# A change to a kernel

A Trainium2 kernel in raw Bass. Each change is traced through the code before it is run; then its result is given, and at the end why.

## The inputs

From the reference program:

~~~python
kernel_name = 'mk_cond_seq_d2_seqx_r4_830f2a'
~~~

The reference program's inputs, by name, type and shape:

~~~text
x: float32 [8, 512, 256]
cond_256: float32 [8, 64]
L0_cond_attn_gamma_w: float32 [256, 64]
L0_cond_attn_beta_w: float32 [256, 64]
L0_cond_W_q: float32 [256, 256]
L0_cond_W_k: float32 [256, 256]
L0_cond_W_v: float32 [256, 256]
L0_cond_W_o: float32 [256, 256]
L0_cond_attn_alpha_w: float32 [256, 64]
L0_cond_ffn_gamma_w: float32 [256, 64]
L0_cond_ffn_beta_w: float32 [256, 64]
L0_cond_gate_w: float32 [1024, 256]
L0_cond_hidden_w: float32 [1024, 256]
L0_cond_out_w: float32 [256, 1024]
L0_cond_out_b: float32 [256]
L0_cond_ffn_alpha_w: float32 [256, 64]
L1_cond_norm_w: float32 [256, 64]
L1_cond_up_w: float32 [2048, 256]
L1_cond_down_w: float32 [256, 1024]
~~~

## The kernel

This version passes the check below. Parts that the changes do not touch are left out, as marked.

~~~python
from contextlib import ExitStack
import concourse.bass as bass
from concourse import mybir
F32 = mybir.dt.float32
F32R = mybir.dt.float32r
F16 = mybir.dt.float16
BF16 = mybir.dt.bfloat16
ALU = mybir.AluOpType
ACT = mybir.ActivationFunctionType
AX_X = mybir.AxisListType.X
P = 128
EPS = 1e-6
QUANT_EPS = 1e-5
ROUND = 12582912.0
def build(nc, x, cond, w, out):
    B, S, D = x.shape
    C = cond.shape[1]
    F = w["gate_w"].shape[0]
# ... lines 19 to 21 left out
    KD = D // P
    KF = F // P
# ... lines 24 to 30 left out
    NCH = 2 * KF
# ... lines 32 to 34 left out
    T_XT1, T_H1, T_HH1, T_HL1 = 3, 4, 5, 5
# ... lines 36 to 41 left out
    T_OT = T_PV + STEPS + 2
    T_OP = (T_OT + 3, T_OT + 4)
    T_SQ2, T_XN2, T_XT2, T_H2, T_HH2, T_HL2 = [T_OT + n for n in (6, 7, 8, 9, 10, 10)]
    T_GH = [T_OT + 13 + n - (n > 5) for n in range(NCH)]
    T_DOWN = [t + 2 for t in T_GH]
# ... lines 47 to 52 left out
    assert T_DOWN[-1] + 1 < 3 * STEPS
# ... lines 54 to 57 left out
    NSC = 5
# ... lines 59 to 65 left out
    with ExitStack() as ctx:
# ... lines 67 to 80 left out
        wout = [sb(f"wout{i}", [P, KF, D], F32R) for i in range(2)]
        wdown = sb("wdown", [P, KF, D], BF16)
# ... lines 83 to 91 left out
        cur = sb("cur", [P, 2, NSC * KD])
# ... lines 93 to 97 left out
        xr = sb("xr", [P, TT, D])
        x1 = sb("x1", [P, TT, D])
        al = sb("al", [P, 3 * D])
        arow = al[0:B, :]
        obrow = xr[0:B, 0, :]
        xn = sb("xn", [P, TT, D])
        stat = sb("stat", [P, 2, 3, TT])
        h32 = sb("h32", [P, KD, S])
# ... lines 106 to 123 left out
        xt = [t[:, :, :].rearrange("p n t -> p (n t)") for t in (th, ug)]
        xn_flat = xn[:, :, :].rearrange("p t d -> p (t d)")
        rest = xt + [xn_flat[:, 0:S], xn_flat[:, S:2 * S]]
# ... lines 127 to 133 left out
        x1_flat = x1[:, :, :].rearrange("p t d -> p (t d)")
# ... lines 135 to 156 left out
        raw_gh = p32_flat[:, 0:2 * KF * D].rearrange("p (n i) -> p n i", i=D)
        raw_out = p32_flat[:, 2 * KF * D:2 * KF * D + KD * F].rearrange("p (n i) -> p n i", i=F)
        core = ps("core", [P, 4, 512])
        smb = [core[:, n, :] for n in range(2)]
        stb = [core[:, 2 + n, :] for n in range(2)]
        core_flat = core[:, :, :].rearrange("p a b -> p (a b)")
        pvb = ps("pvb", [P, 512])
        gen = [ps(f"gen{i}", [P, 512]) for i in range(3)]
        xt_bank = gen[1][:, 0:KD * P]
        down_bank = gen[1][:, D:2 * D]
        qt_bank = pvb[:, :].bitcast(BF16)
        XT_BANK, QK_BANK, V_BANK, OT_BANK, OP_BANK = (2, 0), (0, 1, 1, 2), (0, 2), (0, 1), (1, 2)
        Y_BANK = 2
        wbank = gen + [pvb]
        first_bank = [smb[0], pvb, smb[1], stb[0], stb[1], smb[0], pvb, smb[1], stb[0], pvb, gen[1], gen[0], gen[2]]
        up_bank = smb
        tern_bank = [smb[n].bitcast(BF16) for n in range(2)]
        def two_banks(b, pair):
            return (0, 2) if b == B - 1 else pair
        def gh_bank(b, n):
            return gen[0] if b == B - 1 else gen[n % 2]
        qkv_bank = [smb[1], stb[0], stb[1]]
        names = """past raw_gate_load raw_hidden_load raw_out_load raw_up0_load raw_up1_load raw_down_load raw_qk_load raw_v_load raw_o_load cond_load cond2_load ob_load ident_set consts_set cond_t cond_tc cw_t cw_tc cw2_t cw2_tc
        tab_mm tab_copy tab2_mm tab2_copy stack_first first_qh first_qm first_kh first_km first_kl qkv_t qkv_hi qkv_lo row_mm row_copy row_ob alpha_stored kones
        wt_t wt_hi wt_lo cur_set cur2_set
        xa_load xr_load al_load sq1 ms1 rs1 xn1 xt1 h32_1 hh1 hl1
# ... lines 183 to 189 stand in the diff
        sq3 ms3 rs3 xn3 xt3 h32_3 hh3 hl3 g_mm v2_mm gelu hmul amax qscale q32_ qi_ q_t q_tc d_mm final
        """.split()
        s = {n: sem(n) for n in names}
        def need(eng, name, per, b, k):
            v = b * per + k
            if isinstance(v, int) and (v <= 0 or b >= B):
                return
            eng.wait_ge(s[name], v)
        def ring(b, m):
            return (b * STEPS + m) % NP_BUF
        def past(eng, b):
            if not isinstance(b, int):
                eng.sem_inc(s["past"], 1)
        def run_pipeline(eng, iteration):
            for i in range(-1, B + 1):
                iteration(i, i >= 1, 0 <= i < B, i + 1 < B)
        def ahead(i, z, z_first, z_later):
            b = 0 if (i, z) == (-1, z_first) else i + 2 if z == z_later else B
            return [b] if b < B else []
        def timeline(i, prev, here, prep):
            there = (prep, here, prev)
            def at(z, t):
                return [i + 1 - t // STEPS] if t % STEPS == z and there[t // STEPS] else []
# ... lines 213 to 222 left out
            def at(lag):
                n = step - lag
                return [(n // TT, n % TT)] if 0 <= n < B * TT else []
# ... lines 226 to 236 left out
        def groups(raw, rows, kchunks, dst):
            tiles = [(r, k) for k in range(kchunks) for r in range(rows)]
            return [([raw(r, k) for r, k in tiles[4 * g:4 * g + 4]],
                     [t[:, :, :].rearrange("p k n -> p (k n)")[:, 512 * g:512 * g + 512] for t in dst])
                    for g in range(len(tiles) // 4)]
# ... lines 242 to 244 left out
        WG = (groups(cols(raw_o), KD, KD, wo)
              + groups(cols(raw_gh), 2 * KF, KD, wgh)
              + groups(cols(raw_out), KD, KF, wout))
        assert len(first_bank) == len(WG)
        WG_UP = groups(lambda r, k: raw_up[r // KF][:, r % KF, k * P:(k + 1) * P], 2 * KF, KD, wup)
# ... lines 250 to 265 left out
        def _(sp):
            def need_sp(name, per, b, k):
                need(sp, name, per, b, k)
                past(sp, b)
# ... lines 270 to 274 left out
            for i, n in enumerate(("gate", "hidden")):
                sp.dma_start(raw_gh[:, KF * i:KF * i + KF, :], w[f"{n}_w"].rearrange("(r p) i -> p r i", p=P)).then_inc(s[f"raw_{n}_load"], 16)
# ... lines 277 to 279 left out
            sp.dma_start(obrow[:, :], w["out_b"].rearrange("(o d) -> o d", o=1).broadcast_to([B, D])).then_inc(s["ob_load"], 16)
            def stack(b, tile):
                for n in range(2):
                    need_sp(f"parts{n}_st", 16 * KD, b, 16 * (tile + 1))
                pieces = ((0, GROUP, "stack_first"), (GROUP, HT, "stack0_ld")) if tile == 0 else ((0, HT, "stack1_ld"),)
                for h0, h1, name in pieces:
                    need_sp("st_mm", 2 * STEPS, b - 1, 4 * (tile * HT + h1))
# ... lines 287 to 310 left out
            def v_load(b, tile):
                need_sp("v_st", 16, b, 16)
                need_sp("pv_mm", NG * KT, b - 1, NG * KT // 2 * (tile + 1))
# ... lines 314 to 316 left out
            def shift(b, g):
                n0, n1 = g * GROUP * TT, (g + 1) * GROUP * TT
                need_sp("shift_c", 4 * NG, b, 4 * (g + 1))
                sp.dma_start(shift_d[bass.ds(b, 1), :, n0:n1, :].rearrange("o n m t -> m (o n) t"), shift3[:, :, :]).then_inc(s["shift_st"], 16)
                need_sp("shift_st", 16 * (H // GROUP), b, 16 * (g + 1))
                need_sp("st_mm", 2 * STEPS, b - 1, 4 * GROUP * (g + 1))
                sp.dma_start(qst[KROWS:KROWS + NPART, g * GROUP:(g + 1) * GROUP, :],
                             shift_d[bass.ds(b, 1), :, n0:n1, :].rearrange("o n (h j) t -> (o n) h (j t)", h=GROUP)).then_inc(s["shift_ld"], 16)
            def store_parts(b, j):
                need_sp("qk_l", 2 * KD, b, j + 1)
                sp.dma_start(parts_d[bass.ds(b, 1), j % 2, :, (j // 2) * P:(j // 2 + 1) * P, :].rearrange("o n p t -> p (o n) t"),
                             qk3[:, j % 2, :, :]).then_inc(s[f"parts{j % 2}_st"], 16)
            def load_xa(b):
                need_sp("sq1", TT, b, 0)
                need_sp("xn1", TT, b, 0)
                sp.dma_start(xa[:, :, :], rows_of(x, b)).then_inc(s["xa_load"], 16)
            def load_xr(b):
                need_sp("x1_", 2, b, 0)
                if b == 0:
                    sp.wait_ge(s["row_ob"], 1)
                sp.dma_start(xr[:, :, :], rows_of(x, b)).then_inc(s["xr_load"], 16)
            def store_x2(b):
                need_sp("x2_", 2, b, 2)
                sp.dma_start(rows_of(x2_d, b), x1[:, :, :]).then_inc(s["x2_st"], 16)
            def iteration(i, prev, here, prep):
                last, nxt = i - 1, i + 1
                if i == B - 1:
                    sp.wait_ge(s["v_mm"], TT // 2 * B)
                    sp.dma_start(raw_down.rearrange("p (r i) -> p r i", i=F), w["down_w"].rearrange("(r p) i -> p r i", p=P)).then_inc(s["raw_down_load"], 16)
# ... lines 346 to 352 stand in the diff
                    sp.dma_start(al[:, :], alpha_d[bass.ds(last, 1), :].broadcast_to([P, 3 * D])).then_inc(s["al_load"], 16)
                if here:
                    v_load(i, 1)
                    shift(i, 1)
                    load_xr(i)
                if i + 2 < B:
                    load_xa(i + 2)
                if prep and i != -1:
                    store_parts(nxt, 0)
                    store_parts(nxt, 1)
                if i == -1:
                    first_stack()
                if here:
                    shift(i, 2)
                if prep:
                    if i != -1:
                        stack(nxt, 0)
                    store_parts(nxt, 2)
                    store_parts(nxt, 3)
                if here:
                    shift(i, 3)
                if prep:
                    need_sp("v_h", TT // 2, nxt, TT // 2)
# ... lines 376 to 400 left out
            def load_tile(b, t):
                if t == 0:
                    sp.wait_ge(s["x2_st"], 16 * (b + 1))
                need_sp("xn3", TT, b, t + 1 - TT)
# ... lines 405 to 407 left out
            def first_half(at):
# ... lines 409 to 411 left out
                for b, t in at(L_DOWN):
                    need_sp("final", TT, b, t + 1)
                    sp.dma_start(tile_of(out, b, t), x1_b[:, t, :]).then_inc(s[f"out_st{t}"], 16)
            def second_half(at):
                for b, t in at(0):
                    if b == 0 and t == 0:
                        sp.wait_ge(s["pv_mm"], NG * KT * B)
                    need_sp("final", TT, b, t + 1 - TT)
# ... lines 420 to 425 left out
        def _(pool):
# ... lines 427 to 435 left out
            pool.wait_ge(s["consts_set"], 3)
            def rstd(b, i):
                need(pool, f"sq{i}", TT, b, TT)
                past(pool, b)
                st = stat[:, i % 2]
                pool.tensor_scalar(st[:, 1, :], st[:, 0, :], 1.0 / D, EPS, ALU.mult, ALU.add).then_inc(s[f"ms{i}"], 1)
                need(pool, f"ms{i}", 1, b, 1)
                pool.tensor_tensor(st[:, 2, :], st[:, 1, :], half_pow[:, :], ALU.pow).then_inc(s[f"rs{i}"], 1)
            def h_lo(b, i, h):
                for k in range(1 if (b, i) == (0, 1) else KD):
                    need(pool, f"hh{i}", KD, b, k + 1)
                    pool.tensor_tensor(h[1][:, k, :], h32[:, k, :], h[0][:, k, :].bitcast(F32), ALU.subtract).then_inc(s[f"hl{i}"], 1)
            def qk_parts(b, j):
                need(pool, "qk_m", 2 * KD, b, j + 1)
                if b == 0 and j >= 2:
                    pool.wait_ge(s[f"parts{j % 2}_st"], 16)
                if (b, j) == (0, 2):
                    pool.wait_ge(s["first_kl"], 1)
                if (b, j) != (0, 1):
                    pool.tensor_tensor(qk3[:, j % 2, 2, :], rest[j], qk3[:, j % 2, 1, :], ALU.subtract).then_inc(s["qk_l"], 2 if (b, j) == (0, 2) else 1)
            def bias(b):
# ... lines 457 to 465 stand in the diff
                for t in range(TT):
                    pool.tensor_scalar(xn[:, t, :], xa[:, t, :], stat[:, 1, 2, t:t + 1], None, ALU.mult).then_inc(s["xn1"], 1)
            def a_low(b, n):
                need(pool, "ah", NCH, b, n + 1)
                need(pool, "y_mm", NCH, b, n - 1)
                pool.tensor_tensor(a2[1][:, n % 2, :], a32[:, n % 2, :], a2[0][:, n % 2, :].bitcast(F32), ALU.subtract).then_inc(s["a_lo"], 1)
            def iteration(i, *there):
                at, stream = timeline(i, *there)
                for z in range(STEPS):
                    for b in at(z, T_SQ2):
                        rstd(b, 2)
                    for n, t in enumerate(T_GH):
                        for b in at(z, t + 1):
                            if b != B - 1:
                                a_low(b, n)
                    for b in ahead(i, z, Z_SQ0, Z_SQ1[-1]):
                        rstd(b, 1)
                    for b in ahead(i, z, Z_XN0, Z_XN1):
                        if b > 0:
                            first_norm(b)
                    for b in at(z, T_HL1):
                        h_lo(b, 1, hp)
                    for b in at(z, T_HL2):
                        h_lo(b, 2, hs)
                    for j, t in enumerate(T_QK):
                        for b in at(z, t + 2):
                            qk_parts(b, j)
                    if isinstance(i, int) and i == -1 and z == T_V[1] + 3:
# ... lines 494 to 499 stand in the diff
                        for b in at(z, T_DOWN[KF * (c + 1) - 1] + 1):
                            second_residual(b, c)
                    for n, t in enumerate(T_GH):
                        for b in at(z, t):
                            if b == B - 1:
                                a_low(b, n)
                    run_between(i, z, first_half, second_half)
            def rstd_b(b, t):
                need(pool, "sq3", TT, b, t + 1)
                past(pool, b)
                pool.tensor_scalar(stat[:, 1, 1, t:t + 1], stat[:, 1, 0, t:t + 1], 1.0 / D, EPS, ALU.mult, ALU.add).then_inc(s["ms3"], 1)
                need(pool, "ms3", TT, b, t + 1)
                pool.tensor_tensor(stat[:, 1, 2, t:t + 1], stat[:, 1, 1, t:t + 1], half_pow[:, 0:1], ALU.pow).then_inc(s["rs3"], 1)
            def h_lo_b(b, t):
                need(pool, "hh3", TT, b, t + 1)
                a = slice(t * P, (t + 1) * P)
                pool.tensor_tensor(hp[1][:, :, a], h32_b[:, :, a], hp[0][:, :, a].bitcast(F32), ALU.subtract).then_inc(s["hl3"], 1)
            def integers(b, t):
                if b == 0 and t == 0:
                    pool.wait_ge(s["up_t"], len(WG_UP))
                need(pool, "q32_", TT, b, t + 1)
                need(pool, "q_t", TT, b, t - 1)
                past(pool, b)
                pool.tensor_scalar(qi[t % 2], q32[t % 2], -ROUND, 1.0, ALU.add, ALU.mult).then_inc(s["qi_"], 1)
# ... lines 524 to 528 left out
            def second_half(at):
                for b, t in at(L_Q):
                    integers(b, t)
            run_pipeline(pool, iteration)
            run_after(first_half, second_half)
        @block.scalar
        def _(act):
            def split_hi(gs, t_sem, hi_sem, banks, g0=0, g1=None):
                for g in range(g0, len(gs) if g1 is None else g1):
                    act.wait_ge(s[t_sem], g + 1)
                    act.copy(gs[g][1][0], banks[g % len(banks)][:, :]).then_inc(s[hi_sem], 1)
            act.dma_start(xa[:, :, :], rows_of(x, 0)).then_inc(s["xa_load"], 16)
            for i, n in enumerate(("W_q", "W_k", "W_v")):
                act.dma_start(raw_qkv[:, KD * i:KD * i + KD, :], w[n].rearrange("(r p) i -> p r i", p=P)).then_inc(s["raw_v_load" if n == "W_v" else "raw_qk_load"], 16)
            def other_tables():
                act.wait_ge(s["cw2_t"], 1)
                act.copy(x1_flat[0:C, 0:(NSC - NFIRST) * D], core_flat[0:C, 2 * S:2 * S + (NSC - NFIRST) * D]).then_inc(s["cw2_tc"], 1)
                act.copy(cwT_rows, pvb[0:C, :]).then_inc(s["cw2_tc"], 1)
            def squares(b, i, src, t0=0, t1=TT):
                for t in range(t0, t1):
                    act.activation(xn[:, t, :], src[:, t, :], ACT.Square, accum_out=stat[:, i % 2, 0, t:t + 1]).then_inc(s[f"sq{i}"], 1)
            def xnorm_rest(b):
# ... lines 551 to 556 stand in the diff
                    act.copy(h[0][:, k, :], h32[:, k, :]).then_inc(s[f"hh{i}"], 1)
            def exp(b, m):
                for k in range(2):
                    need(act, "st_mm", 2 * STEPS, b, 2 * m + k + 1)
                    if k == 0:
                        need(act, "pv_mm", NG * KT, b, (m - NP_BUF) // 2 + 1)
                    act.activation(p32[:, ring(b, m), k * S:(k + 1) * S], stb[k], ACT.Exp, scale=SCALE).then_inc(s["exp_"], 1)
            def o_out(b, g):
                need(act, "pv_mm", NG * KT, b, KT * (g + 1))
                need(act, "o_tr", NG, b, g)
                act.copy(oraw[:, :], pvb[:, :]).then_inc(s["o_raw"], 1)
            def tanh(b, n):
                need(act, "gh_mm", NCH, b, n + 1)
                if n == 0:
                    need(act, "qk_l", 2 * KD, b + 2, 2)
                need(act, "u_", NCH, b, n - 1)
                act.activation(th[:, n % 2, :], gh_bank(b, n)[:, 0:HALF], ACT.Tanh, scale=0.5).then_inc(s["tanh_"], 1)
            def a_high(b, n):
                need(act, "a_", NCH, b, n + 1)
                need(act, "y_mm", NCH, b, n - 1)
                act.copy(a2[0][:, n % 2, :], a32[:, n % 2, :]).then_inc(s["ah"], 1)
            def qk_high(b, j):
# ... lines 579 to 583 left out
                act.copy(qk3[:, j % 2, 0, :], gen[QK_BANK[j]][:, :]).then_inc(s["qk_h"], 1)
            def v_high(b, j):
                need(act, "v_mm", TT // 2, b, j + 1)
                need(act, "v_st", 16, b, 0)
                act.copy(v3[:, 2 * j:2 * j + 2, :, 0:DH], gen[V_BANK[j]][:, :].rearrange("p (t h d) -> p t h d", t=2, h=H)).then_inc(s["v_h"], 1)
            def qk_middle(b, j):
# ... lines 590 to 593 left out
                act.copy(qk3[:, j % 2, 1, :], rest[j]).then_inc(s["qk_m"], 1)
# ... lines 595 to 600 left out
            def o_high(b):
                need(act, "gh_mm", NCH, b, 0)
                for k in range(KD):
                    need(act, "o_t", KD, b, k + 1)
                    act.copy(hs[0][:, k, :], gen[two_banks(b, OT_BANK)[k]][:, :]).then_inc(s["oh"], 1)
            def iteration(i, *there):
                at, stream = timeline(i, *there)
                for z in range(STEPS):
                    for b, m in stream(z, T_PV + 1):
                        if m % (2 * KT) == 2 * KT - 1:
                            o_out(b, m // (2 * KT))
                    for b in at(z, T_XN2 + 1):
                        xnorm_rest(b)
                    for j, t in enumerate(T_QK):
                        for b in at(z, t + 1):
                            qk_high(b, j)
                    for j, t in enumerate(T_V):
                        for b in at(z, t + 1):
                            v_high(b, j)
                    for n, t in enumerate(T_GH):
                        for b in at(z, t + 1):
                            if b != B - 1:
                                tanh(b, n)
                    for b, m in stream(z, T_ST):
                        exp(b, m)
                    for j, t in enumerate(T_QK):
                        for b in at(z, t + 2):
# ... lines 628 to 633 stand in the diff
                        need(act, "v_mm", TT // 2, b, 0)
                        h_hi(b, 1, hp)
                        if b == 0:
                            split_hi(WG_QKV, "qkv_t", "qkv_hi", qkv_bank, 1, 3)
                    if i == -1 and z in W_HI:
                        split_hi(WG, "wt_t", "wt_hi", first_bank, *W_HI[z])
                    if i == -1 and z == T_QK[1] + 2:
                        act.wait_ge(s["first_kh"], 16)
                        first_rows(act, kst, 1, K_PARTS, 0)
                        act.wait_ge(s["first_km"], 16)
                        first_rows(act, kst, 1, K_PARTS, 1)
                    if i == -1 and z == Z_REST + 1:
                        other_tables()
                    for b in at(z, T_SQ2):
                        need(act, "x1_", 2, b, 2)
                        need(act, "xt1", KD, b + 2, KD)
                        squares(b, 2, x1)
                    for b in at(z, T_HH2):
                        h_hi(b, 2, hs)
                    for n, t in enumerate(T_GH):
                        for b in at(z, t + 1):
                            if b != B - 1:
                                a_high(b, n)
                    for t in range(TT):
                        for b in ahead(i, z, Z_SQ0, Z_SQ1[t]):
                            need(act, "xa_load", 16, b, 16)
                            need(act, "qk_l", 2 * KD, b, 0)
                            need(act, "xt2", KD, b - 3, KD)
# ... lines 662 to 671 left out
            def split_up(n):
                act.wait_ge(s["up_t"], n + 1)
                act.copy(WG_UP[UP_ORDER[n]][1][0], up_bank[n % 2]).then_inc(s["up_hi"], 1)
            def first_half(at):
                for b, t in at(L_HH3):
# ... lines 677 to 681 left out
                    act.copy(hp[0][:, :, a], h32_b[:, :, a]).then_inc(s["hh3"], 1)
# ... lines 683 to 703 left out
        def _(dve):
            dve.wait_ge(s["cond_t"], 1)
            dve.tensor_copy(condT[:, :], gen[0][0:C, 0:B]).then_inc(s["cond_tc"], 1)
# ... lines 707 to 709 left out
            def first_tables():
                dve.wait_ge(s["tab_mm"], 1)
                dve.tensor_copy(table[:, 0:nf, :].rearrange("p n b -> p (n b)"), gen[1][:, 0:nf * B]).then_inc(s["tab_copy"], 1)
                dve.wait_ge(s["tab_copy"], 1)
                dve.tensor_copy(cur[:, 0, 0:nf].unsqueeze(2), table[:, 0:nf, bass.ds(0, 1)]).then_inc(s["cur_set"], 1)
            def other_tables():
                dve.wait_ge(s["tab2_mm"], 1)
                dve.tensor_copy(table[:, nf:nt - KD, :].rearrange("p n b -> p (n b)"), gen[1][:, 0:(nt - KD - nf) * B]).then_inc(s["tab2_copy"], 1)
                dve.tensor_scalar(table[:, nt - KD:nt, :].rearrange("p n b -> p (n b)"), gen[1][:, (nt - KD - nf) * B:(nt - nf) * B], 1.0, None, ALU.add).then_inc(s["tab2_copy"], 1)
                dve.wait_ge(s["row_mm"], 1)
                dve.tensor_copy(arow[:, 0:2 * D], gen[0][0:B, :]).then_inc(s["row_copy"], 1)
                dve.wait_ge(s["row_copy"], 1)
                dve.wait_ge(s["ob_load"], 16)
                dve.tensor_tensor(arow[:, 2 * D:3 * D], arow[:, D:2 * D], obrow[:, :], ALU.mult).then_inc(s["row_ob"], 1)
# ... lines 724 to 728 left out
            def xnorm(b, i, src, n):
                need(dve, f"rs{i}", 1, b, 1)
                for t in range(n):
                    dve.tensor_scalar(xn[:, t, :], src[:, t, :], stat[:, i % 2, 2, t:t + 1], None, ALU.mult).then_inc(s[f"xn{i}"], 1)
            def affine(b, i, gamma, beta, c):
                for k in range(KD):
                    need(dve, f"xt{i}", KD, b, k + 1)
                    scale = cur[:, c, gamma * KD + k:gamma * KD + k + 1]
                    if beta is None:
                        dve.tensor_scalar(h32[:, k, :], gen[XT_BANK[k]][:, :], scale, None, ALU.mult).then_inc(s[f"h32_{i}"], 1)
                    else:
                        dve.tensor_scalar(h32[:, k, :], gen[XT_BANK[k]][:, :], scale, cur[:, c, beta * KD + k:beta * KD + k + 1],
                                          ALU.mult, ALU.add).then_inc(s[f"h32_{i}"], 1)
            def tiles(t):
                return t.rearrange("p (t d) -> p t d", t=2)
            def scaled(name, to, src, col):
                dve.tensor_tensor(tiles(to), tiles(src[:, :]),
                                  al[:, col:col + D].unsqueeze(1).broadcast_to([P, 2, D]), ALU.mult).then_inc(s[name], 1)
            def maxima(b, n):
                need(dve, "smax_mm", 2 * STEPS, b, n + 1)
                dve.tensor_reduce(negmax[:, n // TT, n % TT:n % TT + 1], smb[n % 2], AX_X, ALU.max, negate=True).then_inc(s["smax"], 1)
            def shift_parts(b, g):
                turned = smb[0][0:GROUP * TT, 0:P]
                need(dve, "shift_t", NG, b, g + 1)
                need(dve, "shift_st", 16 * NG, b, 16 * g)
                dve.tensor_copy(shift3[:, 0, :], turned).then_inc(s["shift_c"], 1)
                need(dve, "shift_c", 4 * NG, b, 4 * g + 1)
                dve.tensor_tensor(shift32[:, :], turned, shift3[:, 0, :], ALU.subtract).then_inc(s["shift_c"], 1)
                need(dve, "shift_c", 4 * NG, b, 4 * g + 2)
                dve.tensor_copy(shift3[:, 1, :], shift32[:, :]).then_inc(s["shift_c"], 1)
                need(dve, "shift_c", 4 * NG, b, 4 * g + 3)
                dve.tensor_tensor(shift3[:, 2, :], shift32[:, :], shift3[:, 1, :], ALU.subtract).then_inc(s["shift_c"], 1)
            def heads_out(b, g):
                need(dve, "o_tr", NG, b, g + 1)
                need(dve, "o_norm", NG, b, g)
                pv = pvb[:, :].rearrange("p (q h w) -> p q h w", q=TT, w=VW)
                dve.reciprocal(orec[:, :, :].unsqueeze(3), pv[:, :, :, DH:DH + 1]).then_inc(s["o_rec"], 1)
                need(dve, "o_rec", NG, b, g + 1)
                if g == 0:
                    need(dve, "o_t", KD, b, 0)
                dve.tensor_tensor(o[:, :, g * GROUP * DH:(g + 1) * GROUP * DH].rearrange("p q (h d) -> p q h d", d=DH), pv[:, :, :, 0:DH],
# ... lines 770 to 775 stand in the diff
                    dve.tensor_tensor(qk3[:, 1, 2, :], rest[1], qk3[:, 1, 1, :], ALU.subtract).then_inc(s["first_kl"], 1)
            def o_low(b):
                for k in range(KD):
                    need(dve, "oh", KD, b, k + 1)
                    dve.tensor_tensor(hs[1][:, k, :], gen[two_banks(b, OT_BANK)[k]][:, :], hs[0][:, k, :].bitcast(F32), ALU.subtract).then_inc(s["ol"], 1)
# ... lines 781 to 793 stand in the diff
                                         in1=gh_bank(b, n)[:, 0:HALF], op0=ALU.add, op1=ALU.mult).then_inc(s["u_"], 1)
                need(dve, "u_", NCH, b, n + 1)
                need(dve, "a_lo", NCH, b, n - 1)
                dve.scalar_tensor_tensor(out=a32[:, n % 2, :], in0=ug[:, n % 2, :], scalar=0.5,
                                         in1=gh_bank(b, n)[:, HALF:2 * HALF], op0=ALU.mult, op1=ALU.mult).then_inc(s["a_"], 1)
            def second_scaling(b, c):
                need(dve, "y_mm", NCH, b, KF * (c + 1))
                scaled("yt", h32[:, c, :], gen[Y_BANK], D)
            def ternary_weights(step):
                if step == 0:
                    dve.wait_ge(s["raw_down_load"], 16)
                    dve.tensor_reduce(wabs[:, :], raw_down, AX_X, ALU.add, apply_absolute_value=True).then_inc(s["wsum"], 1)
                if step == 2:
                    dve.wait_ge(s["wsum_mm"], 1)
                    dve.tensor_scalar(wmean[:, :], smb[1][:, 0:1], 1.0 / (D * F), QUANT_EPS, ALU.mult, ALU.max).then_inc(s["wq_"], 1)
                    dve.wait_ge(s["wq_"], 1)
                    dve.reciprocal(winv[:, :], wmean[:, :]).then_inc(s["wq_"], 1)
                    dve.wait_ge(s["wq_"], 2)
                    dve.tensor_scalar(raw_down, raw_down, winv[:, 0:1], 1.0, ALU.mult, ALU.min).then_inc(s["wq_"], 1)
                if step == 3:
                    dve.wait_ge(s["wq_"], 3)
                    dve.tensor_scalar(raw_down, raw_down, -1.0, ROUND, ALU.max, ALU.add).then_inc(s["wq_"], 1)
                if step == 4:
                    dve.wait_ge(s["wq_"], 4)
                    dve.wait_ge(s["xt2"], KD * (B - 1))
                    dve.wait_ge(s["qk_l"], 2 * KD * B)
                    dve.tensor_scalar(tern, raw_down, ROUND, None, ALU.subtract).then_inc(s["tern"], 1)
                if step >= 5:
                    n = step - 5
                    dve.wait_ge(s["tern_t_"], n + 1)
                    dve.tensor_copy(wdown[:, n * KF // 2:(n + 1) * KF // 2, :].rearrange("p k n -> p (k n)"), tern_bank[n]).then_inc(s["tern_c"], 1)
            def split_up(n):
                hi, lo = WG_UP[UP_ORDER[n]][1]
                dve.wait_ge(s["up_hi"], n + 1)
                dve.tensor_tensor(lo, up_bank[n % 2], hi.bitcast(F32), ALU.subtract).then_inc(s["up_lo"], 1)
            def iteration(i, *there):
                at, stream = timeline(i, *there)
                for z in range(STEPS):
                    for b in at(z, T_DOWN[KF - 1] + 1):
                        second_scaling(b, 0)
                    for b, m in stream(z, T_PV + 2):
                        if m % (2 * KT) == 2 * KT - 1:
                            heads_out(b, m // (2 * KT))
                    for g, t in enumerate(T_TURN):
                        for b in at(z, t):
                            shift_parts(b, g)
                    for b, m in stream(z, T_MAX):
                        maxima(b, 2 * m)
                    for n, t in enumerate(T_GH):
                        for b in at(z, t + 1):
                            if b != B - 1:
                                swiglu(b, n)
                    for b, m in stream(z, T_MAX):
# ... lines 847 to 854 stand in the diff
                            split_lo(WG_QKV, "qkv_hi", "qkv_lo", qkv_bank, 0, 1)
                            first_tables()
                        else:
                            if b == 1:
# ... lines 859 to 867 stand in the diff
                            split_lo(WG_QKV, "qkv_hi", "qkv_lo", qkv_bank, 1, 3)
                    for c in range(2):
                        for b in at(z, T_OP[c] + 1):
                            first_residual(b, c)
                    for b in at(z, T_H2):
                        need(dve, "cur2_set", 1, b, 1)
                        need(dve, "hl1", KD, b + 2, KD)
                        affine(b, 2, 2, 3, 1)
                    for b in at(z, T_OT + 1):
                        o_low(b)
                    for j, t in enumerate(T_QK):
                        for b in at(z, t + 1):
                            qk_rest(b, j)
                    for b in at(z, T_XN2):
                        xnorm(b, 2, x1, TT // 2)
                        dve.tensor_copy(cur[:, 1, :].unsqueeze(2), table[:, :, bass.ds(b, 1)]).then_inc(s["cur2_set"], 1)
                    if i == -1 and z in W_LO:
                        split_lo(WG, "wt_hi", "wt_lo", first_bank, *W_LO[z])
                    if i == B - 1 and z in Z_TERN:
                        ternary_weights(Z_TERN.index(z))
                    for n, t in enumerate(T_GH):
# ... lines 889 to 895 left out
            def norm_b(b, t):
                if t == 0:
                    need(dve, "h32_3", KD * TT, b, 0)
                    dve.tensor_copy(cur[:, 0, :].unsqueeze(2), table[:, :, bass.ds(b, 1)]).then_inc(s["cur_set"], 1)
                need(dve, "rs3", TT, b, t + 1)
                dve.tensor_scalar(xn_b[:, t, :], xa[:, t, :], stat[:, 1, 2, t:t + 1], None, ALU.mult).then_inc(s["xn3"], 1)
            def scale_b(b, t):
# ... lines 903 to 906 left out
                if t == 0:
                    need(dve, "cur_set", 1, b, B + 1)
                for k in range(KD):
                    dve.tensor_scalar(h32_b[:, k, t * P:(t + 1) * P], xt_bank[:, k * P:(k + 1) * P], cur[:, 0, 4 * KD + k:4 * KD + k + 1],
                                      None, ALU.mult).then_inc(s["h32_3"], 1)
            def h_mul(b, t, c):
                need(dve, "gelu", 2 * TT, b, 2 * t + c + 1)
                need(dve, "v2_mm", 2 * TT, b, 2 * t + c + 1)
                dve.tensor_tensor(hb[t % 2][:, c * S:(c + 1) * S], stb[c], ge[:, c, :], ALU.mult).then_inc(s["hmul"], 1)
            def quantise(b, t):
# ... lines 917 to 920 left out
                dve.tensor_scalar(q[1], q[0], QUANT_EPS, 1.0 / 127.0, ALU.max, ALU.mult).then_inc(s["qscale"], 1)
                need(dve, "qscale", 3 * TT, b, 3 * t + 1)
                dve.reciprocal(q[2], q[1]).then_inc(s["qscale"], 1)
                dve.tensor_scalar(q[3], q[1], wmean[:, 0:1], None, ALU.mult).then_inc(s["qscale"], 1)
                need(dve, "qscale", 3 * TT, b, 3 * t + 3)
                need(dve, "qi_", TT, b, t - 1)
                dve.tensor_scalar(q32[t % 2], hb[t % 2], q[2], ROUND, ALU.mult, ALU.add).then_inc(s["q32_"], 1)
# ... lines 928 to 931 left out
            def finish(b, t):
# ... lines 933 to 935 left out
                dve.scalar_tensor_tensor(out=x1_b[:, t, :], in0=down_bank, scalar=qs[:, t, 3:4],
                                         in1=xr_b[:, t, :], op0=ALU.mult, op1=ALU.add).then_inc(s["final"], 1)
# ... lines 938 to 956 left out
        def _(pe):
# ... lines 958 to 964 left out
            pe.transpose(gen[0][0:C, 0:B], condr[:, :], ident[0:B, 0:B]).then_inc(s["cond_t"], 1)
# ... lines 966 to 980 left out
            for i in range(NFIRST):
                for k in range(KD):
                    n = i * KD + k
                    last = pe.matmul(gen[1][:, n * B:(n + 1) * B], cwT_first[:, i, k * P:(k + 1) * P], condT[:, :], start=True, stop=True)
            last.then_inc(s["tab_mm"], 1)
            def other_tables(step):
# ... lines 987 to 996 left out
                else:
                    pe.wait_ge(s["cw2_tc"], 2)
                    for i in range(NSC - NFIRST):
                        for k in range(KD):
                            n = i * KD + k
                            last = pe.matmul(gen[1][:, n * B:(n + 1) * B], cwT_rest[:, i, k * P:(k + 1) * P], condT[:, :], start=True, stop=True)
                    last.then_inc(s["tab2_mm"], 1)
                    pe.matmul(gen[0][0:B, :], condT[:, :], cwT_rows, start=True, stop=True).then_inc(s["row_mm"], 1)
# ... lines 1005 to 1024 left out
            def norm_t(b, i):
                need(pe, f"xn{i}", TT, b, TT)
                for k in range(KD):
                    for t in range(TT):
                        last = pe.transpose(gen[XT_BANK[k]][:, t * P:(t + 1) * P], xn[:, t, k * P:(k + 1) * P], ident[:, :])
                    last.then_inc(s[f"xt{i}"], 1)
# ... lines 1031 to 1065 left out
                need(pe, "o_raw", NG, b, g + 1)
                for q in range(TT):
                    last = pe.transpose(pvb[:, q * P:(q + 1) * P], oraw[:, q * P:(q + 1) * P], ident[:, :])
                last.then_inc(s["o_tr"], 1)
            def project_qk(b, j):
                if j == 0:
                    need(pe, "hl1", KD, b, KD)
                if b == 0 and j < 2:
                    pe.wait_ge(s["qkv_lo"], 2 + j)
                for name, per, other, k in ((), (("xt_", 2, b - 2, 1),), (("qk_r", 2 * KD, b, 2),), (("h32_2", KD, b - 2, 1), ("xt_", 2, b - 2, 2)))[j]:
                    need(pe, name, per, other, k)
                col0 = ((j % 2) * KD + j // 2) * P
                exact(gen[QK_BANK[j]][:, :], [(col(wqkv, k, col0, P), col(hp, k, 0, S)) for k in range(KD)]).then_inc(s["qk_mm"], 1)
            def project_v(b, j):
                if j == 0:
                    need(pe, "h32_2", KD, b - 2, 2)
                need(pe, "qk_r", 2 * KD, b, (1, 2 * KD)[j])
                for t in range(2):
                    last = exact(gen[V_BANK[j]][:, t * D:(t + 1) * D],
                                 [(col(hp, k, (2 * j + t) * P, P), col(wqkv, k, 2 * D, D)) for k in range(KD)])
                last.then_inc(s["v_mm"], 1)
            def turn_o(b):
# ... lines 1088 to 1093 stand in the diff
                    last.then_inc(s["o_t"], 1)
            def project_o(b, c):
                if c == 0:
                    need(pe, "ol", KD, b, KD)
                if c == 1:
                    need(pe, "yt", 2, b, 0)
                    need(pe, "h32_1", KD, b + 2, 1)
                for t in range(2):
                    last = exact(gen[two_banks(b, OP_BANK)[c]][:, t * D:(t + 1) * D],
                                 [(col(oT, k, (2 * c + t) * P, P), col(wo, k, 0, D)) for k in range(KD)])
                last.then_inc(s["oproj"], 1)
            def gate_hidden(b, n):
                c, j = n // KF, n % KF
                if n == 0:
                    need(pe, "hl2", KD, b, KD)
                    need(pe, "v_h", TT // 2, b + 2, 1)
                need(pe, "a_", NCH, b, n if b == B - 1 else n - 1)
                for k2 in range(2):
                    last = exact(gh_bank(b, n)[:, k2 * HALF:(k2 + 1) * HALF],
                                 [(col(wgh, k, k2 * F + j * P, P), col(hs, k, c * HALF, HALF)) for k in range(KD)])
                last.then_inc(s["gh_mm"], 1)
            def swiglu_down(b, n):
                c, j = n // KF, n % KF
                if n == 0:
                    need(pe, "v_h", TT // 2, b + 2, 2)
                if n == KF:
                    need(pe, "yt", 2, b, 1)
                need(pe, "ah", NCH, b, n + 1)
                need(pe, "a_lo", NCH, b, n + 1)
                for t in range(2):
                    last = exact(gen[Y_BANK][:, t * D:(t + 1) * D],
                                 [([p[:, n % 2, t * P:(t + 1) * P] for p in a2], [p[:, j, :] for p in wout])],
                                 start=(j == 0 and t == 0), stop=(j == KF - 1), skip_group_check=True)
                last.then_inc(s["y_mm"], 1)
            def ternary_weights(step):
# ... lines 1129 to 1132 left out
                if step >= 5:
# ... lines 1134 to 1136 left out
                    for j in range(KF // 2):
                        for r in range(KD):
                            a = r * F + (n * KF // 2 + j) * P
# ... lines 1140 to 1156 left out
            def iteration(i, *there):
                at, stream = timeline(i, *there)
                for z in range(STEPS):
# ... lines 1160 to 1183 left out
                    for b in at(z, T_XT1):
                        need(pe, "v_h", TT // 2, b, 0)
                        need(pe, "yt", 2, b - 3, 2)
                        need(pe, "ol", KD, b - 2, 1)
# ... lines 1188 to 1191 left out
                    for c in range(2):
                        for b in at(z, T_OP[c]):
# ... lines 1194 to 1210 left out
                    for n, t in enumerate(T_DOWN):
# ... lines 1212 to 1238 left out
            def q_transpose(b, t):
# ... lines 1240 to 1243 left out
                for j in range(KF):
                    last = pe.transpose(qt_bank[:, j * P:(j + 1) * P], qi[t % 2][:, j * P:(j + 1) * P], ident_bf[:, :])
                last.then_inc(s["q_t"], 1)
            def down(b, t):
# ... lines 1248 to 1250 left out
                for j in range(KF):
                    last = pe.matmul(down_bank, qT[t % 2][:, j * P:(j + 1) * P], wdown[:, j, :], start=(j == 0), stop=(j == KF - 1))
# ... lines 1253 to 1286 left out
~~~

## The check

Each version is built for the chip and then run in the instruction-level simulator with its race detector on. The run must end, and the outputs must be finite and agree with the reference within bounds. A version can fail by a data race, a semaphore race, a deadlock, NaN or inf, wrong values, a read of memory that it has not written, or a refusal by the build. The simulator fills memory that was never written with NaN and refuses most reads of bytes that still belong to an earlier tile.

## Change 1, to the kernel above

~~~diff
--- before.py
+++ after.py
@@ -183,7 +183,7 @@
         qk_mm qk_h qk_r qk_m qk_l v_mm v_h parts0_st parts1_st v_st stack0_ld stack1_ld v0_ld v1_ld
         smax_mm smax shift_t shift_c shift_st shift_ld
         st_mm exp_ pv_mm o_raw o_tr o_rec o_norm
-        o_t oh ol oproj xt_ x1_ x1b sq2 ms2 rs2 xn2 xt2 h32_2 hh2 hl2
+        o_t oh ol oproj xt_ x1_ x1b ym sq2 ms2 rs2 xn2 xt2 h32_2 hh2 hl2
         gh_mm tanh_ u_ a_ ah a_lo y_mm yt x2_ x2_st
         wsum wsum_mm wq_ tern tern_t_ tern_c up_t up_hi up_lo
         x2_ld0 x2_ld1 x2_ld2 x2_ld3 xr_ld0 xr_ld1 xr_ld2 xr_ld3 out_st0 out_st1 out_st2 out_st3
@@ -346,7 +346,7 @@
                 if not isinstance(i, int) or i >= 2:
                     store_x2(i - 2)
                 if prev:
-                    need_sp("yt", 2, last, 0)
+                    need_sp("x2_", 2, last, 0)
                     need_sp("x1b", 1, last, 0)
                     if last == 0:
                         sp.wait_ge(s["alpha_stored"], 16)
@@ -457,9 +457,19 @@
                 need(pool, "xn2", TT, b, TT)
                 need(pool, "al_load", 16, b, 16)
                 pool.tensor_tensor(x1[:, :, :], x1[:, :, :], al[:, 2 * D:3 * D].unsqueeze(1).broadcast_to([P, TT, D]), ALU.add).then_inc(s["x1b"], 1)
+            def first_residual(b, c):
+                if c == 0:
+                    need(pool, "xr_load", 16, b, 16)
+                    need(pool, "x2_st", 16, b, 0)
+                need(pool, "xt_", 2, b, c + 1)
+                pool.tensor_tensor(x1[:, 2 * c:2 * c + 2, :], xt[c].rearrange("p (t d) -> p t d", t=2), xr[:, 2 * c:2 * c + 2, :], ALU.add).then_inc(s["x1_"], 1)
             def second_residual(b, c):
                 need(pool, "x1b", 1, b, 1)
                 need(pool, "yt", 2, b, c + 1)
+                if c == 1:
+                    y = h32[:, 1, :].rearrange("p (t d) -> p t d", t=2)
+                    pool.tensor_tensor(y, y, al[:, D:2 * D].unsqueeze(1).broadcast_to([P, 2, D]), ALU.mult).then_inc(s["ym"], 1)
+                    need(pool, "ym", 1, b, 1)
                 pool.tensor_tensor(x1[:, 2 * c:2 * c + 2, :], h32[:, c, :].rearrange("p (t d) -> p t d", t=2), x1[:, 2 * c:2 * c + 2, :], ALU.add).then_inc(s["x2_"], 1)
             def first_norm(b):
                 need(pool, "rs1", 1, b, 1)
@@ -494,6 +504,9 @@
                         pool.wait_ge(s["qk_l"], 2 * KD)
                         pool.memset(kst[KROWS:KROWS + NPART, :, :], 1.0).then_inc(s["kones"], 1)
                         pool.wait_ge(s["kones"], 1)
+                    for c in range(2):
+                        for b in at(z, T_OP[c] + 1):
+                            first_residual(b, c)
                     for b in at(z, T_BIAS):
                         bias(b)
                     for c in range(2):
@@ -551,6 +564,17 @@
                 need(act, "rs2", 1, b, 1)
                 for t in range(TT // 2, TT):
                     act.activation(xn[:, t, :], x1[:, t, :], ACT.Copy, scale=stat[:, 0, 2, t:t + 1]).then_inc(s["xn2"], 1)
+            def affine(b):
+                need(act, "cur_set", 1, b, 1)
+                need(act, "x2_", 2, b - 3, 2)
+                for k in range(KD):
+                    need(act, "xt1", KD, b, k + 1)
+                    act.activation(h32[:, k, :], gen[XT_BANK[k]][:, :], ACT.Identity, bias=cur[:, 0, KD + k:KD + k + 1],
+                                   scale=cur[:, 0, k:k + 1]).then_inc(s["h32_1"], 1)
+            def y_out(b):
+                need(act, "y_mm", NCH, b, NCH)
+                need(act, "h32_2", KD, b, KD)
+                act.copy(h32[:, 1, :], gen[Y_BANK][:, :]).then_inc(s["yt"], 1)
             def h_hi(b, i, h):
                 for k in range(KD):
                     need(act, f"h32_{i}", KD, b, k + 1)
@@ -628,6 +652,11 @@
                             qk_middle(b, j)
                     for b in at(z, T_OT + 1):
                         o_high(b)
+                    for b in at(z, T_DOWN[2 * KF - 1] + 1):
+                        y_out(b)
+                    for b in at(z, T_H1):
+                        if b > 0:
+                            affine(b)
                     if i == -1 and z == Z_XN0:
                         split_hi(WG_QKV, "qkv_t", "qkv_hi", qkv_bank, 0, 1)
                     for b in at(z, T_HH1):
@@ -770,6 +799,8 @@
                                   orec[:, :, :].unsqueeze(3).broadcast_to([P, TT, GROUP, DH]), ALU.mult).then_inc(s["o_norm"], 1)
             def qk_rest(b, j):
                 need(dve, "qk_h", 2 * KD, b, j + 1)
+                if j < 2:
+                    need(dve, "x1_", 2, b - 2, j + 1)
                 dve.tensor_tensor(rest[j], gen[QK_BANK[j]][:, :], qk3[:, j % 2, 0, :], ALU.subtract).then_inc(s["qk_r"], 1)
                 if (b, j) == (0, 1):
                     dve.wait_ge(s["qk_m"], 2)
@@ -781,13 +812,9 @@
             def first_residual(b, c):
                 if c == 0:
                     need(dve, "al_load", 16, b, 16)
-                    need(dve, "xr_load", 16, b, 16)
-                    need(dve, "x2_st", 16, b, 0)
                     need(dve, "qk_l", 2 * KD, b + 1, 2 * KD)
                 need(dve, "oproj", 2, b, c + 1)
                 scaled("xt_", xt[c], gen[two_banks(b, OP_BANK)[c]], 0)
-                need(dve, "xt_", 2, b, c + 1)
-                dve.tensor_tensor(x1[:, 2 * c:2 * c + 2, :], tiles(xt[c]), xr[:, 2 * c:2 * c + 2, :], ALU.add).then_inc(s["x1_"], 1)
             def swiglu(b, n):
                 need(dve, "tanh_", NCH, b, n + 1)
                 dve.scalar_tensor_tensor(out=ug[:, n % 2, :], in0=th[:, n % 2, :], scalar=1.0,
@@ -847,8 +874,6 @@
                         maxima(b, 2 * m + 1)
                     if i == -1 and z == Z_REST + 4:
                         other_tables()
-                    for b in at(z, T_DOWN[2 * KF - 1] + 1):
-                        second_scaling(b, 1)
                     for b in ahead(i, z, Z_XN0, Z_XN1):
                         if b == 0:
                             xnorm(b, 1, xa, TT)
@@ -859,9 +884,9 @@
                                 dve.wait_ge(s["tab2_copy"], 2)
                             dve.tensor_copy(cur[:, 0, :].unsqueeze(2), table[:, :, bass.ds(b, 1)]).then_inc(s["cur_set"], 1)
                     for b in at(z, T_H1):
-                        need(dve, "cur_set", 1, b, 1)
-                        need(dve, "x2_", 2, b - 3, 2)
-                        affine(b, 1, 0, 1, 0)
+                        if b == 0:
+                            need(dve, "cur_set", 1, b, 1)
+                            affine(b, 1, 0, 1, 0)
                         if i == -1:
                             dve.wait_ge(s["hh1"], KD)
                             dve.tensor_tensor(hp[1][:, 1, :], h32[:, 1, :], hp[0][:, 1, :].bitcast(F32), ALU.subtract).then_inc(s["hl1"], 1)
@@ -1088,6 +1113,8 @@
                 need(pe, "o_norm", NG, b, NG)
                 need(pe, "a_", NCH, b, 0)
                 need(pe, "v_h", TT // 2, b + 1, TT // 2)
+                if b == B - 1:
+                    need(pe, "yt", 2, b, 0)
                 for k in range(KD):
                     for t in range(TT):
                         last = pe.transpose(gen[two_banks(b, OT_BANK)[k]][:, t * P:(t + 1) * P], o[:, t, k * P:(k + 1) * P], ident[:, :])
~~~

### Trace

1. Hunks in diff order.
 - Names: adds semaphore `ym`.
 - SP: the `al` reload waits `x2_` instead of `yt`.
 - Pool: new `first_residual` (`xt`, `xr` into `x1`, inc `x1_`). `second_residual` c=1 multiplies `h32[:,1]` by `al` and waits `ym`. The call stands after `qk_parts` and before `bias`.
 - ACT: new `affine` (`gen[2]`, `gen[0]`, `cur[:,0]` into `h32`, inc `h32_1`) and `y_out` (`gen[2]` into `h32[:,1]`, inc `yt`), called after `o_high`.
 - DVE: `qk_rest` waits `x1_` for j<2. `first_residual` keeps only the scaling. `second_scaling(b,1)` goes. `affine` on DVE stays for b=0.
 - PE: `turn_o(B-1)` waits `yt`.

2. `al` reload. For last=2 the wait is `x2_` >= 4, so blocks 0 and 1 are complete. Those increments follow Pool's `ym` read, and behind them lies `yt`, whose odd counts carry DVE's read of `al[:,D:2D]`. `x1b` covers Pool's other read. `x2_` also follows DVE's `xt_` scaling through `x1_`. A new stall on SP? `store_x2(i-2)` just above already waits `x2_` >= 2(i-2)+2, which is the same number. Closed.

3. Pool `first_residual`, bytes. `need(pool,"xt_",2,b,c+1)` orders the read of `xt[c]`; `xr_load` orders `xr`; `x2_st` >= 16b orders the overwrite of `x1` after the store of b-1. All operands are SBUF, so Pool may take them. `load_xr(b)` waits `x1_` >= 2b, now signalled by the actual reader. `sq2` waits both `x1_`, and `bias` waits `xn2`, which lies behind them.

4. Who overwrites `xt[c]` (`th`, `ug`) after Pool's read? `qk_rest(b,j)` for j<2 writes `rest[j]` and now waits `x1_` of b-2 at j+1. `tanh` and `swiglu` of b need `gh_mm`, behind `hl2`, `xn2`, `sq2` and both `x1_`. The next `scaled` on DVE comes after DVE's own `swiglu(b-1)`, which waited on that chain. Closed for the last blocks too, where `need` on b+2 returns without waiting.

5. Can Pool stall on `xt_` while DVE needs Pool? DVE `first_residual(b,0)` waits all `qk_l` of b+1. For that, `qk_rest(b+1,3)` at T_QK[3]+1 must already precede DVE's residual at T_OP[0]+1, since it stands later inside a step. So `qk_parts(b+1,3)` comes at T_QK[3]+2, no later than Pool's residual step, and it stands before the new call within a step. Closed.

6. Second loop: `qk_rest(b,1)` waits `x1_`(b-2,2), which needs DVE `first_residual(b-2,1)` earlier on DVE and Pool's residual ahead of `qk_parts(b,1)`. PE's `norm_t` at z=3 waits `ol` of b-2, so T_OT falls near z<=3 and T_OP[1]+1 at about 6 to 8. `project_qk(b,0)` waits `hl1`, issued at z=5, and j=1 comes later still; its `qk_parts` sits at T_QK[1]+2. The order appears sound, but T_QK and T_PV are left out, so a same-step collision is not fully excluded.

7. ACT `affine(b)`, b>0. RAW: `cur_set` >= b+1, `xt1` >= 2b+k+1. WAR on `h32`: for b=1 the readers `hl1`(0) finished before PE's `project_qk(0)`, which PE issued before `norm_t(1)`, so `xt1` carries that. For b=3, `x2_` >= 2 puts Pool's read of block 0's y first. `scale=` and `bias=` are [P,1] fp32 columns, a form the Trainium skill's ScalarE page gives as func(scale*in+bias).

8. WAR on `cur[:,0]`: DVE copies block b with no printed wait on `h32_1`, and ACT now reads block b-1's values. What orders them? In iteration i the copy is for i+2 at Z_XN1, and `affine(i+1)` is at z=4. ACT's squares of i+2 wait `qk_l` >= 4(i+2); Pool's `first_norm(i+2)` waits `rs1`, so in Pool's queue all `qk_parts(i+1)` precede Z_XN1. DVE's `qk_rest(i+1,j)` runs one step before `qk_parts` and therefore before the copy, and it waited `qk_h`, behind `project_qk`, `hl1`, `hh1` and `h32_1`. Closed by `need(dve, "qk_h", 2 * KD, b, j + 1)`. For b=1 the earlier affine is DVE's own, and the same wait covers it.

9. Semaphores with two incrementing engines. `h32_1`: DVE gives 1 and 2; ACT waited both in `h_hi(0)` before `affine(1)`. `yt`: DVE gives 2b+1. PE waits it at n=KF, so ACT's 2b+2, behind `y_mm` = NCH(b+1), follows. DVE's next increment needs `y_mm` of b+1, behind `project_o(b+1,1)`, which waited `yt` >= 2(b+1). No count can be met by the wrong increment.

10. `y_out`: it writes `h32[:,1]` after `h32_2`. Readers `hh2` and `hl2` precede `gh_mm` and so `y_mm`. Pool then reads after `yt`, multiplies in place, waits `ym` >= b+1, and adds. DVE still scales half 0. The values are the same product and sum.

11. Tail of `h32`: `affine(B-1,2)` on DVE has no active `hl1` wait. It still waits `xt2`, behind `xn2`, `sq2` and `x1_`, and Pool issued that after `x2_st` >= 16(B-1), hence after block B-2's y was read. Closed.

12. Bank gen[2] after `y_out(b)`. `project_o(b+1,1)` waits `yt`; `norm_t(b+3)` waits `yt`(b,2). `turn_o(B-1)` writes gen[2] through `two_banks` and used to be covered by DVE order; the added wait `yt` >= 2(B-1) replaces that. Its producers sit in an earlier iteration, so no loop. The after phase waits `x2_st`, behind `yt`.

13. ACT stalls: `affine(b)` at z=4 needs `xt1`, whose PE waits are `v_h`, `yt` of b-3, `ol` of b-2 and `xn1`. ACT's `o_high` comes earlier in its queue. `y_out` needs the last `ah`, issued by ACT two steps before. `x2_`(b-3) was produced an iteration earlier. No cycle.

14. Weighing: every moved access has an ordering chain, counts agree, and operands are legal. The riskiest new access is ACT's read of `cur[:,0]` against DVE's overwrite, closed by the `qk_h` wait. The residue is the left-out step constants of step 6. The forecast is a pass.

Verdict before the run: it passes the check (chance of passing: 82 in 100).

### Result

The version passed the check. It also gave the right result on a Trainium2 chip.

## Why change 1 passed

A near version failed with a data race:

~~~text
PsumBankConflict: PSUM bank conflict (core 0): PE WRITE(gen2) and the earlier Activation READ(gen2) both use PSUM bank 7, partitions 0-31, and nothing orders them: the earlier instruction is Activation instruction #1026 and engine PE is only synchronized with Activation instructions through #1025.
Prior Instruction I-4688 : ACT TensorCopy wait:S[h32_2]>=14 out=[dt.float32@h32_set+512:[[1024, 128], [1, 512]]] in=[dt.float32@gen2_set:[[512, 128], [1, 512]]]  update:S[yt]++1
[cut]
~~~

From that version to this one:

~~~diff
--- before.py
+++ after.py
@@ -347,5 +347,5 @@
                     store_x2(i - 2)
                 if prev:
-                    need_sp("yt", 2, last, 0)
+                    need_sp("x2_", 2, last, 0)
                     need_sp("x1b", 1, last, 0)
                     if last == 0:
@@ -1114,4 +1114,6 @@
                 need(pe, "a_", NCH, b, 0)
                 need(pe, "v_h", TT // 2, b + 1, TT // 2)
+                if b == B - 1:
+                    need(pe, "yt", 2, b, 0)
                 for k in range(KD):
                     for t in range(TT):
~~~

The easiest place to break was the handoff of `gen[2]`. The change moves the last read of `gen[Y_BANK]` for a block from DVE's `second_scaling(b, 1)` to ACT's `y_out`. Because `two_banks` returns `(0, 2)` for `b == B - 1`, `turn_o(B-1)` writes that same bank.

In the passing kernel DVE did this read, and `turn_o` waits `o_norm`, which DVE also increments. DVE's queue order likely placed the read first, though the schedule constants are partly left out. `o_norm` says nothing about the ACT copy in `y_out`. What orders it now is `if b == B - 1: need(pe, "yt", 2, b, 0)`.

The near version lacked that wait. Its message names an ACT copy from `gen2` into `h32` at offset 512, waiting `h32_2>=14` and incrementing `yt`. That is `y_out`. With KD = 2, 14 is block 6, which fits B = 8 and a wait of `yt >= 14`. PE was synchronised through ACT #1025, one short of the reader #1026. The message does not name the PE instruction; `turn_o(B-1)` is likely.

The deciding rule, from the message, is that a PE write and an earlier ACT read of one bank and the same partitions must be ordered. The Trainium skill's PSUM page agrees.

The SP hunk prevents nothing extra: `store_x2(i - 2)` already waits `x2_` for the same count.

The trace in hindsight. Step 12 decided it: it found that `turn_o(B-1)` lost the cover of DVE order and that the added `yt >= 2(B-1)` wait replaces it. 

Step 2 also holds: 2(i-2)+2 equals 2(i-1), so the SP wait adds no new stall.

Step 14 named ACT's read of `cur[:,0]` as riskiest, while the near version failed at the bank of step 12.

Steps 5, 6, 12 and 13 rested in part on left-out schedule constants or queue positions. The pass settles the doubt of step 6 about a same-step collision, and the no-loop claims of steps 12 and 13, for this schedule.

To carry over. When the last read of a PSUM bank moves from one engine to another, look for every later writer of that bank, special cases such as the last block included, whose only cover was a semaphore of the old engine, and check that it now waits on the new reader.
